# A change to a kernel

A Trainium2 kernel in raw Bass. Each change is traced through the code before it is run; then its result is given, and at the end why.

## The inputs

From the reference program:

~~~python
kernel_name = 'mk_conv_seq_d2_conv_nchw16_r2_356d16'
_drawn_inputs = setup_inputs
def setup_inputs(seed: int=0):
    np.random.seed(seed)
    _w = jnp.asarray
    def _rec_inputs():
        import jax
        import jax.numpy as jnp
        _gk = jax.random.key(seed)
        x = -7.109e-05 + 0.9999 * jax.random.normal(jax.random.fold_in(_gk, 1), (1, 16, 1024, 1024), jnp.float32)
        return x
    x = _rec_inputs()
    def _L0_conv_setup():
        import jax, jax.numpy as jnp
        import numpy as np
        EPS = 1e-06
        key = jax.random.key(seed)
        k0, k1, k2 = jax.random.split(key, 3)
        B, H, S, MW = (1, 16, 1024, 32)
        x = jax.random.normal(k0, (B, H, S, S), dtype=jnp.float32)
        W1 = jax.random.normal(k1, (1, MW), dtype=jnp.float32)
        b1 = jnp.zeros((MW,), dtype=jnp.float32)
        W2 = jax.random.normal(k2, (MW, H), dtype=jnp.float32) * (1.0 / np.sqrt(MW))
        b2 = jnp.zeros((H,), dtype=jnp.float32)
        c = jnp.float32(0.1)
        L_multiplier = jnp.float32(1.0)
        init_L = jnp.float32(512.0)
        return {'x': x, 'W1': W1, 'b1': b1, 'W2': W2, 'b2': b2, 'c': c, 'L_multiplier': L_multiplier, 'init_L': init_L}
    _L0_conv_all = _L0_conv_setup()
    _L0_conv_in = {k: v for k, v in _L0_conv_all.items() if k in ('W1', 'b1', 'W2', 'b2', 'c', 'L_multiplier', 'init_L')}
    del _L0_conv_all
    def _L1_conv_setup():
        import jax, jax.numpy as jnp
        import numpy as np
        B, N, T, S = (1, 16, 1024, 1024)
        G, I = (1, 2)
        M = N // G
        key = jax.random.key(seed)
        ks = jax.random.split(key, 8)
        return {'inputs': jax.random.normal(ks[0], (B, N, T, S), dtype=jnp.float32), 'qw1': jax.random.normal(ks[1], (B, T, G, I, M), dtype=jnp.float32) * 0.05, 'qw2': jax.random.normal(ks[2], (B, T, G, I, M), dtype=jnp.float32) * 0.05, 'kw1': jax.random.normal(ks[3], (B, S, G, I, M), dtype=jnp.float32) * 0.05, 'kw2': jax.random.normal(ks[4], (B, S, G, I, M), dtype=jnp.float32) * 0.05, 'qdd': jax.random.normal(ks[5], (B, T, G, M), dtype=jnp.float32) * 0.05, 'kdd': jax.random.normal(ks[6], (B, S, G, M), dtype=jnp.float32) * 0.05, 'w': jax.random.normal(ks[7], (G, M, M), dtype=jnp.float32) * 0.02}
    _L1_conv_all = _L1_conv_setup()
    _L1_conv_in = {k: v for k, v in _L1_conv_all.items() if k in ('qw1', 'qw2', 'kw1', 'kw2', 'qdd', 'kdd', 'w')}
    del _L1_conv_all
    return {'x': x, 'L0_conv_W1': _L0_conv_in['W1'], 'L0_conv_b1': _L0_conv_in['b1'], 'L0_conv_W2': _L0_conv_in['W2'], 'L0_conv_b2': _L0_conv_in['b2'], 'L0_conv_c': _L0_conv_in['c'], 'L0_conv_L_multiplier': _L0_conv_in['L_multiplier'], 'L0_conv_init_L': _L0_conv_in['init_L'], 'L1_conv_qw1': _L1_conv_in['qw1'], 'L1_conv_qw2': _L1_conv_in['qw2'], 'L1_conv_kw1': _L1_conv_in['kw1'], 'L1_conv_kw2': _L1_conv_in['kw2'], 'L1_conv_qdd': _L1_conv_in['qdd'], 'L1_conv_kdd': _L1_conv_in['kdd'], 'L1_conv_w': _L1_conv_in['w']}
def setup_inputs(seed=0):
    import zlib
    import numpy as np
    out = dict(_drawn_inputs(seed))
    spreads = {'L0_conv_b1': (0.0, 0.1), 'L0_conv_b2': (0.0, 0.1)}
    factors = {'L1_conv_qw1': 4.033, 'L1_conv_qw2': 4.011, 'L1_conv_kw1': 3.98, 'L1_conv_kw2': 3.996}
    for name, (base, spread) in spreads.items():
        noise = np.random.default_rng([zlib.crc32(name.encode()), seed]).standard_normal(out[name].shape)
        drawn = base * np.exp(spread * noise) if base else spread * noise
        out[name] = jnp.asarray(drawn.astype(out[name].dtype))
    for name, factor in factors.items():
        out[name] = (out[name] * factor).astype(out[name].dtype)
    return out
~~~

## The kernel

This version passes the check below.

~~~python
import concourse.bass as bass
from concourse import mybir
F32 = mybir.dt.float32
ALU = mybir.AluOpType
ACT = mybir.ActivationFunctionType
P = 128
H = 16
S = 1024
BLOCKS = P // H
W = S // BLOCKS
REGIONS = S // W
HID = 32
SLOTS = P // HID
ROWS = 8
COLS = ROWS * W
BANK = 512
CHUNK = 32
CHUNKS = W // CHUNK
LAG = CHUNK // ROWS
CATCH_UP = (8, 10, 12, 15)
RING = 4
PAIRS = CHUNK // (2 * ROWS)
TILES = W // ROWS
HALF = REGIONS // 2
SETUP_TILES = 2
TABLE = S + W - 1
DMA = 16
PER_CHUNK = BLOCKS * DMA
EPS = 1e-6
def build(nc, x, W1, b1, W2, b2, c, L_mult, init_L, qw1, qw2, kw1, kw2, qdd, kdd, w, out):
    a_mats = nc.dram_tensor("a_mats", (REGIONS, CHUNKS, H, H * CHUNK), F32, kind="Internal").ap()
    b_mats = nc.dram_tensor("b_mats", (BLOCKS, CHUNKS, H, H * CHUNK), F32, kind="Internal").ap()
    from contextlib import ExitStack
    with ExitStack() as ctx:
        def sb(name, shape):
            return ctx.enter_context(nc.sbuf_tensor(name, shape, F32))
        def sem(name):
            return ctx.enter_context(nc.semaphore(name))
        y = sb("y", [P, W, W])
        mixed = sb("mixed", [P, W, W])
        mats = sb("mats", [P, 2, P, CHUNK])
        x_last = sb("x_last", [P, CHUNK, W])
        hidden = sb("hidden", [P, RING, COLS])
        log_table = sb("log_table", [P, TABLE])
        row_scale = sb("row_scale", [P, S])
        w2_blocks = sb("w2_blocks", [P, 2, P])
        ident = sb("ident", [P, P])
        w1_col = sb("w1_col", [P, 1])
        b1_col = sb("b1_col", [P, 1])
        b2_col = sb("b2_col", [P, 2])
        relu_b1 = sb("relu_b1", [P, 1])
        zero_col = sb("zero_col", [P, 1])
        slot_col = sb("slot_col", [P, 1])
        c_col = sb("c_col", [P, 1])
        thr_col = sb("thr_col", [P, 3])
        a_inputs = sb("a_inputs", [P, 896])
        spare_b = mixed[:].rearrange("p t s -> p (t s)")
        spare_a = x_last[:].rearrange("p t s -> p (t s)")
        comp = {"a": spare_a[:, 0:2048], "b": spare_b[:, 0:2048]}
        term = {"a": spare_a[:, 2048:4096], "b": spare_b[:, 2048:4096]}
        turned = {"a": term["a"], "b": spare_b[:, 4096:6144]}
        first = {"a": a_inputs[:, 0:256], "b": spare_b[:, 6144:6400]}
        second = {"a": a_inputs[:, 256:512], "b": spare_b[:, 6400:6656]}
        diag = {"a": a_inputs[:, 512:640], "b": spare_b[:, 6656:6784]}
        w_eye = a_inputs[:, 640:896]
        main = ctx.enter_context(nc.psum_tensor("main", [P, 2, COLS], F32))
        bias = ctx.enter_context(nc.psum_tensor("bias", [P, 2, COLS], F32))
        weights_in = {"a": sem("weights_in_a"), "b": sem("weights_in_b")}
        consts_in = sem("consts_in")
        w2_in = sem("w2_in")
        w1_in = sem("w1_in")
        b2_in = sem("b2_in")
        zeroed = sem("zeroed")
        mats_zeroed = sem("mats_zeroed")
        indices_made = sem("indices_made")
        ident_made = sem("ident_made")
        dve_step = sem("dve_step")
        logs_wanted = sem("logs_wanted")
        logs_made = sem("logs_made")
        tables_made = sem("tables_made")
        comp_made = sem("comp_made")
        a_transposed = sem("a_transposed")
        a_turned = sem("a_turned")
        b_mats_out = sem("b_mats_out")
        a_mats_out = sem("a_mats_out")
        relu_b1_made = sem("relu_b1_made")
        const_bias_made = sem("const_bias_made")
        const_bias_read = sem("const_bias_read")
        x_in = [sem(f"x_in{i}") for i in range(CHUNKS)]
        mats_in = [sem(f"mats_in{i}") for i in range(2)]
        nd_ready = sem("nd_ready")
        nd_dve_ready = sem("nd_dve_ready")
        hidden_ready = sem("hidden_ready")
        hidden_used = sem("hidden_used")
        y_ready = sem("y_ready")
        main_ready = sem("main_ready")
        main_taken = sem("main_taken")
        out_done = sem("out_done")
        def region_tiles(k, T):
            return k * TILES + T
        def hidden_index(k, T, g, groups):
            if groups == 1:
                return k * TILES + T
            return (k - HALF) * (2 * TILES) + (HALF * TILES + g) + T * 2
        def hidden_slot(p, half, g, groups):
            return p * 2 + half if groups == 1 else 2 * half + g
        def nd_by_dve(T_half, g, groups):
            return groups == 2 and T_half == 1 and g == 1
        def nd_index(k, pair_of_tiles, T_half, g, groups):
            if groups == 1:
                return k * TILES + pair_of_tiles * 2 + T_half
            if nd_by_dve(T_half, g, groups):
                return (k - HALF) * (TILES // 2) + pair_of_tiles
            return (k - HALF) * (3 * TILES // 2) + pair_of_tiles * 3 + (HALF * TILES + 2 * T_half + g)
        def make_nd(eng, dst, t0, g):
            logs = log_table[:, bass.ds(t0 - SLOTS * W * g, ROWS)]
            scales = row_scale[:, bass.ds(t0, ROWS)]
            return eng.tensor_tensor(dst.rearrange("p (j s) -> p j s", j=ROWS),
                                     bass.AP(logs.tensor, logs.offset, [list(logs.ap[0]), [1, ROWS], [1, W]]),
                                     bass.AP(scales.tensor, scales.offset, [list(scales.ap[0]), [1, ROWS], [0, W]]),
                                     ALU.mult)
        def b_tile(k, T):
            return k * (2 * TILES) + (SETUP_TILES + T)
        def a_tile(k, T):
            return k * (2 * TILES) + (SETUP_TILES + TILES + T)
        def b_chunk(k, cc):
            return k * (2 * CHUNKS) + cc
        def a_chunk(k, cc):
            return k * (2 * CHUNKS) + (CHUNKS + cc)
        def tiles_before(chunk):
            return chunk * (2 * PAIRS) + SETUP_TILES
        def ring_use(chunk_of, k, cc):
            return k * CHUNKS + (chunk_of(0, cc) // 2 + 1)
        def wait(eng, semaphore, count):
            if not (isinstance(count, int) and count <= 0):
                eng.wait_ge(semaphore, count)
        def each_pair(eng, body, unrolled=False):
            if unrolled:
                for p in range(PAIRS):
                    body(p)
            else:
                with eng.Fori(0, PAIRS) as p:
                    body(p)
        def stages(eng, stage):
            stage(0, mix_a=False, groups=1)
            with eng.Fori(1, HALF) as k:
                stage(k, mix_a=True, groups=1)
            with eng.Fori(HALF, REGIONS) as k:
                stage(k, mix_a=True, groups=2)
            stage(REGIONS, mix_a=True, groups=0)
        def stage_steps(mix_a, groups):
            if not mix_a:
                return [(None, [T]) for T in range(TILES)]
            if not groups:
                return [(T, []) for T in range(TILES)]
            steps, done = [], 0
            for T in range(TILES):
                upto = T - LAG if T < TILES - len(CATCH_UP) else CATCH_UP[T - TILES + len(CATCH_UP)]
                steps.append((T, list(range(done, upto + 1))))
                done = max(done, upto + 1)
            return steps
        def rows(tile, first_row, n):
            return tile[:, bass.ds(first_row, n), :].rearrange("p t s -> p (t s)")
        def slot_of(ring, slot):
            return ring[:, bass.ds(slot, 1), :].rearrange("p o c -> p (o c)")
        block = ctx.enter_context(nc.Block())
        @block.sync
        def _(sp):
            def load_compact(part, v1, v2, vd):
                for dst, src in ((first[part], v1), (second[part], v2)):
                    sp.dma_start(dst.rearrange("p (b i) -> p b i", b=BLOCKS),
                                 src.rearrange("o (b p) g i m -> p (o b) (g i m)", p=P)).then_inc(weights_in[part], DMA)
                sp.dma_start(diag[part].rearrange("p (b m) -> p b m", b=BLOCKS),
                             vd.rearrange("o (b p) g m -> p (o b) (g m)", p=P)).then_inc(weights_in[part], DMA)
            def load_biases():
                for q in range(SLOTS):
                    part = slice(HID * q, HID * (q + 1))
                    sp.dma_start(w1_col[part, :], W1.rearrange("o m -> m o")).then_inc(w1_in, DMA)
                    sp.dma_start(b1_col[part, :], b1.rearrange("(m o) -> m o", o=1)).then_inc(w1_in, DMA)
            sp.dma_start(c_col[:], c.partition_broadcast(P)).then_inc(consts_in, DMA)
            sp.dma_start(thr_col[:, 0:1], L_mult.partition_broadcast(P)).then_inc(consts_in, DMA)
            sp.dma_start(thr_col[:, 1:2], init_L.partition_broadcast(P)).then_inc(consts_in, DMA)
            load_compact("b", kw1, kw2, kdd)
            load_biases()
            def load_x(k, cc):
                into = x_last[:] if cc == CHUNKS - 1 else y[:, cc * CHUNK:(cc + 1) * CHUNK, :]
                for b in range(BLOCKS):
                    sp.dma_start(into[H * b:H * (b + 1)],
                                 x[0, :, bass.ds(k * W + cc * CHUNK, CHUNK), b * W:(b + 1) * W]).then_inc(x_in[cc], DMA)
            def store(k, cc):
                sp.wait_ge(main_taken, tiles_before(a_chunk(k, cc) + 1))
                for b in range(BLOCKS):
                    sp.dma_start(out[0, :, bass.ds(k * W + cc * CHUNK, CHUNK), b * W:(b + 1) * W],
                                 mixed[H * b:H * (b + 1), cc * CHUNK:(cc + 1) * CHUNK, :]).then_inc(out_done, DMA)
            def load_mats(chunk_of, k, cc):
                wait(sp, main_ready, tiles_before(chunk_of(k, cc) - 1))
                slot = cc % 2
                for b in range(BLOCKS):
                    dst = mats[H * b:H * (b + 1), slot, H * b:H * (b + 1), :].rearrange("p n e -> p (n e)")
                    if chunk_of is b_chunk:
                        src = b_mats[b, cc]
                    else:
                        src = a_mats[bass.ds(k, 1), cc].rearrange("o m f -> (o m) f")
                    sp.dma_start(dst, src).then_inc(mats_in[slot], DMA)
            def save_mats(part, mat, taken, done):
                for half in range(2):
                    sp.wait_ge(taken, half + 1)
                    src = turned[part][:, half * COLS:(half + 1) * COLS].rearrange("p (j e) -> p j e", e=CHUNK)
                    dst = mat[:, :, half * (H // 2):(half + 1) * (H // 2), :].rearrange(
                        "b j m (n e) -> (m n) (b j) e", e=CHUNK)
                    sp.dma_start(dst, src).then_inc(done, DMA)
            def stage(k, mix_a, groups):
                if mix_a:
                    if groups:
                        sp.wait_ge(y_ready, region_tiles(k, 0))
                        load_x(k, CHUNKS - 1)
                    load_mats(a_chunk, k - 1, 0)
                    load_mats(a_chunk, k - 1, 1)
                else:
                    load_x(k, 0)
                    sp.wait_ge(zeroed, 2)
                    for q in range(SLOTS):
                        sp.dma_start(bass.AP(w2_blocks, HID * q * 2 * P + H * q, [[2 * P, HID], [P + P // 2, 2], [1, H]]),
                                     bass.AP(W2.tensor, W2.offset, [[H, HID], [0, 2], [1, H]])).then_inc(w2_in, DMA)
                    load_compact("a", qw1, qw2, qdd)
                    sp.dma_start(w_eye, w.rearrange("g m n -> g (m n)").partition_broadcast(P))\
                        .then_inc(weights_in["a"], DMA)
                    for b in range(BLOCKS):
                        sp.dma_start(b2_col[H * b:H * (b + 1), 0:1], b2.rearrange("(h o) -> h o", o=1)).then_inc(b2_in, DMA)
                    for cc in range(1, CHUNKS):
                        load_x(k, cc)
                    save_mats("b", b_mats, main_taken, b_mats_out)
                    sp.wait_ge(b_mats_out, 2 * DMA)
                    sp.wait_ge(mats_zeroed, 2)
                for cc in range(CHUNKS):
                    if mix_a:
                        if groups and cc < CHUNKS - 1:
                            sp.wait_ge(main_ready, tiles_before(a_chunk(k - 1, cc) + 1))
                            load_x(k, cc)
                        if cc + 2 < CHUNKS:
                            load_mats(a_chunk, k - 1, cc + 2)
                        elif groups:
                            load_mats(b_chunk, k, cc + 2 - CHUNKS)
                        store(k - 1, cc)
                    elif cc < 2:
                        load_mats(b_chunk, k, cc)
                if groups:
                    load_mats(b_chunk, k, 2)
                    if not mix_a:
                        save_mats("a", a_mats, a_turned, a_mats_out)
                    load_mats(b_chunk, k, 3)
                if not mix_a:
                    sp.wait_ge(a_mats_out, 2 * DMA)
            stages(sp, stage)
            sp.wait_ge(out_done, REGIONS * CHUNKS * PER_CHUNK)
        @block.gpsimd
        def _(pool):
            nc.gpsimd.iota(log_table[:], pattern=[[1, TABLE]], base=-(W - 1), channel_multiplier=0,
                           allow_small_or_imprecise_dtypes=True).then_inc(indices_made, 1)
            pool.wait_ge(indices_made, 1)
            for q in range(SLOTS):
                nc.gpsimd.iota(slot_col[HID * q:HID * (q + 1), :], pattern=[[1, 1]], base=W * q,
                               channel_multiplier=0, allow_small_or_imprecise_dtypes=True).then_inc(indices_made, 1)
            pool.wait_ge(indices_made, SLOTS + 1)
            nc.gpsimd.memset(ident[:], 0.0).then_inc(ident_made, 1)
            pool.wait_ge(ident_made, 1)
            nc.gpsimd.affine_select(out=ident[:], in_=ident[:], compare_op=ALU.not_equal, fill=1.0, base=0,
                                    pattern=[[-1, P]], channel_multiplier=1).then_inc(ident_made, 1)
            pool.wait_ge(ident_made, 2)
            pool.wait_ge(tables_made, 1)
            pool.wait_ge(logs_made, 2)
            def stage(k, mix_a, groups):
                if not groups:
                    return
                for cc in range(CHUNKS):
                    def pair(p):
                        for half in range(2):
                            T = p * 2 + (2 * PAIRS * cc + half)
                            for g in range(groups):
                                if nd_by_dve(half, g, groups):
                                    continue
                                wait(pool, hidden_used, hidden_index(k, T, g, groups) - (RING - 1))
                                make_nd(pool, slot_of(hidden, hidden_slot(p, half, g, groups)), k * W + T * ROWS, g)\
                                    .then_inc(nd_ready, 1)
                    each_pair(pool, pair, unrolled=(not mix_a and cc == 0))
            stages(pool, stage)
        @block.scalar
        def _(act):
            def zero_mats(slot):
                part = mats[:, slot].rearrange("p n e -> p (n e)")
                nc.scalar.activation(part, zero_col[:].to_broadcast([P, P * CHUNK]), ACT.Copy).then_inc(mats_zeroed, 1)
            act.wait_ge(zeroed, 1)
            zero_mats(0)
            act.wait_ge(logs_wanted, 1)
            nc.scalar.activation(row_scale[:], row_scale[:], ACT.Ln, bias=1.0, scale=c_col[:, 0:1]).then_inc(logs_made, 1)
            act.wait_ge(logs_wanted, 2)
            nc.scalar.activation(log_table[:], log_table[:], ACT.Ln, bias=1.0, scale=c_col[:, 0:1]).then_inc(logs_made, 1)
            act.wait_ge(w1_in, 2 * SLOTS * DMA)
            nc.scalar.activation(relu_b1[:], b1_col[:], ACT.Relu).then_inc(relu_b1_made, 1)
            zero_mats(1)
            def stage(k, mix_a, groups):
                if not groups:
                    return
                for cc in range(CHUNKS):
                    def pair(p):
                        for half in range(2):
                            T = p * 2 + (2 * PAIRS * cc + half)
                            for g in range(groups):
                                made = nd_index(k, p + PAIRS * cc, half, g, groups)
                                act.wait_ge(nd_dve_ready if nd_by_dve(half, g, groups) else nd_ready, made + 1)
                                tile = slot_of(hidden, hidden_slot(p, half, g, groups))
                                nc.scalar.activation(tile, tile, ACT.Relu, bias=b1_col[:, 0:1],
                                                     scale=w1_col[:, 0:1]).then_inc(hidden_ready, 1)
                    each_pair(act, pair, unrolled=(not mix_a and cc == 0))
                    if not mix_a and cc == 0:
                        for half in range(2):
                            act.wait_ge(main_ready, half + 1)
                            nc.scalar.activation(turned["b"][:, half * COLS:(half + 1) * COLS], slot_of(main, half),
                                                 ACT.Copy).then_inc(main_taken, 1)
                if mix_a:
                    act.wait_ge(out_done, k * (CHUNKS * PER_CHUNK))
                else:
                    act.wait_ge(b_mats_out, 2 * DMA)
                with act.Fori(0, TILES // 2) as p:
                    for half in range(2):
                        T = p * 2 + half
                        act.wait_ge(main_ready, b_tile(k, T) + 1)
                        nc.scalar.activation(mixed[:, :, bass.ds(T * ROWS, ROWS)],
                                             slot_of(main, half).rearrange("p (s t) -> p t s", s=ROWS),
                                             ACT.Copy).then_inc(main_taken, 1)
            stages(act, stage)
        @block.vector
        def _(dve):
            steps = [0]
            def step(instruction):
                steps[0] += 1
                instruction.then_inc(dve_step, 1)
                dve.wait_ge(dve_step, steps[0])
            def absolute(ap):
                return dve.scalar_tensor_tensor(out=ap, in0=ap, scalar=-1.0, in1=ap, op0=ALU.mult, op1=ALU.max)
            dve.memset(zero_col[:], 0.0).then_inc(zeroed, 1)
            dve.memset(w2_blocks[:], 0.0).then_inc(zeroed, 1)
            dve.wait_ge(consts_in, 3 * DMA)
            step(absolute(c_col[:]))
            step(dve.tensor_tensor(thr_col[:, 2:3], thr_col[:, 0:1], thr_col[:, 1:2], ALU.mult))
            step(absolute(thr_col[:, 2:3]))
            dve.wait_ge(indices_made, SLOTS + 1)
            step(dve.tensor_scalar(row_scale[:], log_table[:, W - 1:], thr_col[:, 2:3], None, ALU.max))
            dve.sem_inc(logs_wanted, 1)
            dve.tensor_scalar(log_table[:], log_table[:], slot_col[:, 0:1], 0.0, ALU.subtract, ALU.max)\
               .then_inc(logs_wanted, 1)
            def square(ap):
                return ap.rearrange("p (b m n) -> p b m n", b=BLOCKS, m=H)
            def rank_one(part, i, dst):
                shape = [P, BLOCKS, H, H]
                u = first[part].rearrange("p (b i m) -> p b i m", b=BLOCKS, i=2)[:, :, i, :]
                v = second[part].rearrange("p (b i m) -> p b i m", b=BLOCKS, i=2)[:, :, i, :]
                return dve.tensor_tensor(square(dst), u.unsqueeze(3).to_broadcast(shape),
                                         v.unsqueeze(2).to_broadcast(shape), ALU.mult)
            def diagonal(ap, blocks):
                return bass.AP(ap.tensor, ap.offset, [list(ap.ap[0]), [H * H, blocks], [H + 1, H]])
            def compact(part):
                dve.wait_ge(weights_in[part], DMA * (3 + (part == "a")))
                if part == "a":
                    eye = diagonal(w_eye, 1)
                    step(dve.tensor_scalar(eye, eye, 1.0, None, ALU.add))
                rank_one(part, 0, comp[part])
                step(rank_one(part, 1, term[part]))
                step(dve.tensor_tensor(comp[part], comp[part], term[part], ALU.add))
                if part == "a":
                    whole = comp[part].rearrange("p (b f) -> p b f", b=BLOCKS)
                    step(dve.tensor_tensor(whole, whole, w_eye.unsqueeze(1).to_broadcast([P, BLOCKS, H * H]), ALU.add))
                on = diagonal(comp[part], BLOCKS)
                dve.tensor_tensor(on, on, diag[part].rearrange("p (b m) -> p b m", b=BLOCKS), ALU.add)\
                   .then_inc(comp_made, 1)
            dve.wait_ge(logs_made, 1)
            step(dve.tensor_scalar(row_scale[:], row_scale[:], EPS, None, ALU.add))
            dve.reciprocal(row_scale[:], row_scale[:]).then_inc(tables_made, 1)
            compact("b")
            dve.wait_ge(b2_in, BLOCKS * DMA)
            step(dve.tensor_copy(b2_col[:, 1:2], b2_col[:, 0:1]))
            dve.wait_ge(const_bias_made, 1)
            dve.tensor_tensor(b2_col[P // 2:, 1:2], b2_col[P // 2:, 0:1], bias[P // 2:, 1, 0:1], ALU.add)\
               .then_inc(const_bias_read, 1)
            dve.wait_ge(const_bias_read, 1)
            def finish_tile(k, T, half):
                dve.wait_ge(main_taken, b_tile(k, TILES - 1) + 1)
                dve.wait_ge(main_ready, a_tile(k, T) + 1)
                dve.tensor_tensor(rows(mixed, T * ROWS, ROWS), slot_of(main, half), rows(mixed, T * ROWS, ROWS),
                                  ALU.add).then_inc(main_taken, 1)
            def add_bias(k, cc, T, half, groups):
                dve.wait_ge(x_in[cc], k * PER_CHUNK + PER_CHUNK)
                dve.wait_ge(hidden_used, hidden_index(k, T, groups - 1, groups) + 1)
                falling = bass.AP(bias, half * COLS + W - 1, [[2 * COLS, P], [W, ROWS], [-1, W]])
                y_rows = y[:, bass.ds(T * ROWS, ROWS), :]
                x_rows = x_last[:, bass.ds(T * ROWS - cc * CHUNK, ROWS), :] if cc == CHUNKS - 1 else y_rows
                dve.scalar_tensor_tensor(out=y_rows, in0=falling, scalar=b2_col[:, 2 - groups:3 - groups], in1=x_rows,
                                         op0=ALU.add, op1=ALU.add).then_inc(y_ready, 1)
            def stage(k, mix_a, groups):
                for a, biases in stage_steps(mix_a, groups):
                    for T in biases:
                        if groups == 2 and T % 2 == 0:
                            n = hidden_index(k, T + 1, 1, groups)
                            dve.wait_ge(hidden_used, n - (RING - 1))
                            make_nd(dve, hidden[:, 3, :], k * W + (T + 1) * ROWS, 1).then_inc(nd_dve_ready, 1)
                    if a is not None:
                        finish_tile(k - 1, a, a % 2)
                    for T in biases:
                        add_bias(k, T // (2 * PAIRS), T, T % 2, groups)
                if not mix_a:
                    compact("a")
                    for half in range(2):
                        dve.wait_ge(a_transposed, half + 1)
                        dve.tensor_copy(turned["a"][:, half * COLS:(half + 1) * COLS], slot_of(bias, half))\
                           .then_inc(a_turned, 1)
            stages(dve, stage)
        @block.tensor
        def _(pe):
            def transposes(part, psum, ready):
                pe.wait_ge(comp_made, 1 + (part == "a"))
                for half in range(2):
                    for b in range(BLOCKS):
                        at = (2 * b + half) * P
                        mm = pe.transpose(psum[:, half, b * P:(b + 1) * P], comp[part][:, at:at + P], ident[:])
                    mm.then_inc(ready, 1)
            pe.wait_ge(ident_made, 2)
            transposes("b", main, main_ready)
            pe.wait_ge(w2_in, SLOTS * DMA)
            pe.wait_ge(relu_b1_made, 1)
            for g in range(2):
                mm = pe.matmul(bias[:, 1, 0:1], w2_blocks[:, g, :], relu_b1[:, 0:1], start=(g == 0), stop=(g == 1))
            mm.then_inc(const_bias_made, 1)
            pe.wait_ge(const_bias_read, 1)
            def a_rows(k, cc, T, half, first_row):
                pe.wait_ge(main_taken, a_tile(k, T) - 1)
                for j in range(ROWS):
                    mm = pe.matmul(main[:, half, j * W:(j + 1) * W],
                                   mats[:, cc % 2, :, first_row + j], y[:, T * ROWS + j, :], start=True, stop=True)
                mm.then_inc(main_ready, 1)
            def bias_tile(k, T, groups):
                half, p = T % 2, T % (2 * PAIRS) // 2
                wait(pe, y_ready, region_tiles(k, T) - 1)
                pe.wait_ge(hidden_ready, hidden_index(k, T, groups - 1, groups) + 1)
                for at in range(0, COLS, BANK):
                    for g in range(groups):
                        part = slice(0, P) if groups == 1 else slice(P // 2 * g, P // 2 * (g + 1))
                        mm = pe.matmul(bias[part, half, at:at + BANK], w2_blocks[:, g, part],
                                       hidden[:, hidden_slot(p, half, g, groups), at:at + BANK],
                                       start=True, stop=True)
                        if at == COLS - BANK:
                            mm.then_inc(hidden_used, 1)
            def stage(k, mix_a, groups):
                for a, biases in stage_steps(mix_a, groups):
                    if a is not None:
                        cc = a // (2 * PAIRS)
                        if a % (2 * PAIRS) == 0:
                            pe.wait_ge(mats_in[cc % 2], ring_use(a_chunk, k - 1, cc) * PER_CHUNK)
                        a_rows(k - 1, cc, a, a % 2, a * ROWS - cc * CHUNK)
                    for T in biases:
                        bias_tile(k, T, groups)
                if not groups:
                    return
                pe.wait_ge(y_ready, region_tiles(k, TILES))
                for cc in range(CHUNKS):
                    pe.wait_ge(mats_in[cc % 2], ring_use(b_chunk, k, cc) * PER_CHUNK)
                    def columns(p):
                        for half in range(2):
                            T = p * 2 + (2 * PAIRS * cc + half)
                            pe.wait_ge(main_taken, b_tile(k, T) - 1)
                            for j in range(ROWS):
                                at = p * (2 * ROWS) + (half * ROWS + j)
                                mm = pe.matmul(main[:, half, j * W:(j + 1) * W], mats[:, cc % 2, :, at],
                                               y[:, :, cc * CHUNK + at],
                                               start=True, stop=True)
                            mm.then_inc(main_ready, 1)
                    each_pair(pe, columns, unrolled=True)
                    if not mix_a and cc == 1:
                        transposes("a", bias, a_transposed)
            stages(pe, stage)
_INS = ["x", "L0_conv_W1", "L0_conv_b1", "L0_conv_W2", "L0_conv_b2", "L0_conv_c", "L0_conv_L_multiplier",
        "L0_conv_init_L", "L1_conv_qw1", "L1_conv_qw2", "L1_conv_kw1", "L1_conv_kw2", "L1_conv_qdd", "L1_conv_kdd",
        "L1_conv_w"]
def kernel(**inputs):
    import numpy as np
    import concourse.bacc as bacc
    from concourse.bass_utils import run_bass_kernel_spmd
    nc = bacc.Bacc("TRN2", target_bir_lowering=False, num_devices=1)
    arrays, args = {}, []
    for name in _INS:
        a = np.ascontiguousarray(inputs[name])
        if a.ndim < 2 and a.size == 1:
            a = a.reshape(1, 1)
        arrays[f"in_{name}"] = a
        args.append(nc.dram_tensor(f"in_{name}", a.shape, mybir.dt.from_np(a.dtype), kind="ExternalInput").ap())
    result = nc.dram_tensor("out_mixed", (1, H, S, S), F32, kind="ExternalOutput").ap()
    build(nc, *args, result)
    r = run_bass_kernel_spmd(nc, [arrays], core_ids=[0])
    return r.results[0]["out_mixed"]
~~~

## The check

Each version is built for the chip and then run in the instruction-level simulator with its race detector on. The run must end, and the outputs must be finite and agree with the reference within bounds. A version can fail by a data race, a semaphore race, a deadlock, NaN or inf, wrong values, a read of memory that it has not written, or a refusal by the build. The simulator fills memory that was never written with NaN and refuses most reads of bytes that still belong to an earlier tile.

## Change 1, to the kernel above

~~~diff
--- before.py
+++ after.py
@@ -17,7 +17,7 @@
 CHUNK = 32
 CHUNKS = W // CHUNK
 LAG = CHUNK // ROWS
-CATCH_UP = (8, 10, 12, 15)
+CATCH_UP = (8, 9, 11, 13)
 RING = 4
 PAIRS = CHUNK // (2 * ROWS)
 TILES = W // ROWS
@@ -93,6 +93,7 @@
         hidden_ready = sem("hidden_ready")
         hidden_used = sem("hidden_used")
         y_ready = sem("y_ready")
+        y_const_ready = sem("y_const_ready")
         main_ready = sem("main_ready")
         main_taken = sem("main_taken")
         out_done = sem("out_done")
@@ -158,7 +159,9 @@
                 upto = T - LAG if T < TILES - len(CATCH_UP) else CATCH_UP[T - TILES + len(CATCH_UP)]
                 steps.append((T, list(range(done, upto + 1))))
                 done = max(done, upto + 1)
+            steps += [(None, [T]) for T in range(done, TILES)]
             return steps
+        low_half, high_half = slice(0, P // 2), slice(P // 2, P)
         def rows(tile, first_row, n):
             return tile[:, bass.ds(first_row, n), :].rearrange("p t s -> p (t s)")
         def slot_of(ring, slot):
@@ -212,7 +215,7 @@
             def stage(k, mix_a, groups):
                 if mix_a:
                     if groups:
-                        sp.wait_ge(y_ready, region_tiles(k, 0))
+                        sp.wait_ge(main_ready, b_tile(k - 1, 0) + 1)
                         load_x(k, CHUNKS - 1)
                     load_mats(a_chunk, k - 1, 0)
                     load_mats(a_chunk, k - 1, 1)
@@ -317,6 +320,15 @@
                             act.wait_ge(main_ready, half + 1)
                             nc.scalar.activation(turned["b"][:, half * COLS:(half + 1) * COLS], slot_of(main, half),
                                                  ACT.Copy).then_inc(main_taken, 1)
+                        act.wait_ge(const_bias_read, 1)
+                    if groups == 1:
+                        act.wait_ge(x_in[cc], k * PER_CHUNK + PER_CHUNK)
+                        if mix_a:
+                            act.wait_ge(main_ready, tiles_before(a_chunk(k - 1, cc) + 1))
+                        chunk = y[high_half, cc * CHUNK:(cc + 1) * CHUNK, :]
+                        x_chunk = x_last[high_half] if cc == CHUNKS - 1 else chunk
+                        nc.scalar.activation(chunk, x_chunk, ACT.Identity, bias=b2_col[high_half, 1:2])\
+                            .then_inc(y_const_ready, 1)
                 if mix_a:
                     act.wait_ge(out_done, k * (CHUNKS * PER_CHUNK))
                 else:
@@ -388,14 +400,25 @@
                 dve.wait_ge(main_ready, a_tile(k, T) + 1)
                 dve.tensor_tensor(rows(mixed, T * ROWS, ROWS), slot_of(main, half), rows(mixed, T * ROWS, ROWS),
                                   ALU.add).then_inc(main_taken, 1)
+            def falling(half, first_col, first_partition, partitions, n_rows):
+                return bass.AP(bias, first_partition * 2 * COLS + half * COLS + first_col + W - 1,
+                               [[2 * COLS, partitions], [W, n_rows], [-1, W]])
             def add_bias(k, cc, T, half, groups):
                 dve.wait_ge(x_in[cc], k * PER_CHUNK + PER_CHUNK)
                 dve.wait_ge(hidden_used, hidden_index(k, T, groups - 1, groups) + 1)
-                falling = bass.AP(bias, half * COLS + W - 1, [[2 * COLS, P], [W, ROWS], [-1, W]])
-                y_rows = y[:, bass.ds(T * ROWS, ROWS), :]
-                x_rows = x_last[:, bass.ds(T * ROWS - cc * CHUNK, ROWS), :] if cc == CHUNKS - 1 else y_rows
-                dve.scalar_tensor_tensor(out=y_rows, in0=falling, scalar=b2_col[:, 2 - groups:3 - groups], in1=x_rows,
-                                         op0=ALU.add, op1=ALU.add).then_inc(y_ready, 1)
+                x_of, first = (x_last, T * ROWS - cc * CHUNK) if cc == CHUNKS - 1 else (y, T * ROWS)
+                if groups == 2:
+                    dve.scalar_tensor_tensor(out=y[:, T * ROWS:(T + 1) * ROWS, :], in0=falling(half, 0, 0, P, ROWS),
+                                             scalar=b2_col[:, 0:1], in1=x_of[:, first:first + ROWS, :],
+                                             op0=ALU.add, op1=ALU.add).then_inc(y_ready, 1)
+                    return
+                for n in range(2):
+                    top = n * (ROWS // 2)
+                    add = dve.scalar_tensor_tensor(
+                        out=y[low_half, T * ROWS + top:T * ROWS + top + ROWS // 2, :],
+                        in0=falling(half, n * BANK, n * (P // 2), P // 2, ROWS // 2), scalar=b2_col[low_half, 0:1],
+                        in1=x_of[low_half, first + top:first + top + ROWS // 2, :], op0=ALU.add, op1=ALU.add)
+                add.then_inc(y_ready, 1)
             def stage(k, mix_a, groups):
                 for a, biases in stage_steps(mix_a, groups):
                     for T in biases:
@@ -443,8 +466,8 @@
                 pe.wait_ge(hidden_ready, hidden_index(k, T, groups - 1, groups) + 1)
                 for at in range(0, COLS, BANK):
                     for g in range(groups):
-                        part = slice(0, P) if groups == 1 else slice(P // 2 * g, P // 2 * (g + 1))
-                        mm = pe.matmul(bias[part, half, at:at + BANK], w2_blocks[:, g, part],
+                        into = low_half if (g if groups == 2 else at // BANK) == 0 else high_half
+                        mm = pe.matmul(bias[into, half, at:at + BANK], w2_blocks[:, g, P // 2 * g:P // 2 * (g + 1)],
                                        hidden[:, hidden_slot(p, half, g, groups), at:at + BANK],
                                        start=True, stop=True)
                         if at == COLS - BANK:
@@ -461,6 +484,8 @@
                 if not groups:
                     return
                 pe.wait_ge(y_ready, region_tiles(k, TILES))
+                if groups == 1:
+                    pe.wait_ge(y_const_ready, k * CHUNKS + CHUNKS)
                 for cc in range(CHUNKS):
                     pe.wait_ge(mats_in[cc % 2], ring_use(b_chunk, k, cc) * PER_CHUNK)
                     def columns(p):
~~~

### Trace

1. The hunks, in order.
 - `CATCH_UP` becomes (8, 9, 11, 13): bias tiles per step.
 - New semaphore `y_const_ready`.
 - `stage_steps` appends `(None, [T])` for leftover tiles; `low_half` and `high_half` name partitions 0-63 and 64-127.
 - SP: the wait before `load_x(k, CHUNKS - 1)` into `x_last` moves from `y_ready` to `main_ready`.
 - ACT: for `groups == 1`, each chunk gets an Identity pass from `y` or `x_last` to `y`, high half, with bias `b2_col[high_half, 1:2]`.
 - DVE: `falling` becomes a function; `add_bias` with one group makes two 64-partition adds into the low half.
 - PE `bias_tile`: with one group, bank 0 of a half goes to partitions 0-63 and bank 1 to 64-127, both from `w2_blocks[:, 0, 0:64]`.
 - PE `stage`: waits `y_const_ready` before the b product.

2. `stage_steps` for mix_a: T=4 gives [0], T=11 gives [7], T=12 gives [8], T=13 gives [9], T=14 gives [10, 11], T=15 gives [12, 13]; then (None,[14]) and (None,[15]). All 16 tiles appear once. DVE and PE both use the same list and both guard `a is not None`. For `groups=0` and for `not mix_a` the early returns are unchanged. Row safety: bias tile 13 writes y rows 104-111 after `finish_tile(k-1, 15)`, which waited for a tile 15 and so for a tile 13. Closed.

3. PE matmul meaning. The W2 load places group 0 at columns H*q, that is 0-63, and group 1 at 64-127. With one group, at=0 writes `bias[0:64, half, 0:512]` and at=512 writes `bias[64:128, half, 512:1024]`, each with group 0's 64 columns. So rows 0-3 of the tile lie in partitions 0-63 and rows 4-7 in partitions 64-127. The output start partition 64 with 64 columns is the shape that g=1 uses with two groups. `hidden_used` rises once, on at=512; matmuls complete in program order as the Trainium skill states for TensorE, so both banks are covered.

4. DVE reads. n=0: offset half*1024+127, 64 partitions, 4 rows. n=1: offset 64*2048+half*1024+512+127, pitch 2048, so it starts at partition 64, columns 512-1023. Each read matches what step 3 wrote. Is n=1 legal, with PSUM input at partition 64 and output at 0? The SBUF inputs `x_of[low_half]` and `b2_col[low_half]` both start at partition 0, so the rule about two SBUF inputs in different quadrants is met, and only one tensor input is PSUM. The skill's held model treats a differing start quadrant as a matter of timing. No refusal is shown. Rows: n=1 writes y rows T*8+4 to T*8+7, matching. `first` is a local of `add_bias`, so `rank_one` still sees the dictionary.
 The `y_ready` increment sits on the second add; VectorE is strict FIFO, so PE's reuse of the bias half is covered.

5. High half values. Blocks 4-7 hold s from 512 up, and regions 0-3 hold t below 512, so the clamped table gives 0 and the bias is W2 times relu(b1), plus b2. `b2_col[64:, 1:2]` holds exactly that. ACT waits `const_bias_read` >= 1 in stage 0 before the first use. The low half uses column 0, b2 alone, as column 1 had there. Correct.

6. Deadlock? In stage k of mix_a, ACT after the relus of chunk cc waits for a chunk cc of region k-1. cc=0: a tile 3, before bias 0, free. cc=1: a tile 7 comes in PE order after bias 2, whose relu is done. cc=2: a tile 11 follows bias 6; relus through 11 precede it on ACT. Then relus 12-15 run. Relu 15 needs nd 15, which waits `hidden_used` for tiles 0-11; bias 11 comes at a=14. cc=3: a tile 15 precedes bias 12 in its own step, and `x_in[3]` was issued early. `x_in[cc]` for cc<3 needs SP to pass store cc-1, which needs `finish_tile` of that chunk; those follow add_bias at most 6, available. Stage 0: relus 0-3 need no ring release, then `main_ready` 1, 2 and `const_bias_read` come from PE and DVE setup. No cycle.

7. SP's new wait: `main_ready` >= b_tile(k-1,0)+1, that is 3 for k=1. PE reaches that tile only after `y_ready` 16 and `y_const_ready` 4, so both readers of `x_last` in region k-1 are done before the reload. The ACT write to y chunk 3 waits for a tile 15 of k-1. Closed.

8. Other users of `x_last`. `spare_a = x_last[:].rearrange(...)` and `comp = {"a": spare_a[:, 0:2048], ...}`, `term["a"]` is 2048:4096: all 32*128 = 4096 columns, all 128 partitions. DVE's stage 0 ends with `if not mix_a: compact("a")`, whose `rank_one(part, 0, comp[part])` writes there. Before the change DVE itself read `x_last` on all partitions, so its own wait on `dve_step` at the eye step of `compact("a")` ordered it. Now the high half is read by ACT, `x_chunk = x_last[high_half] if cc == CHUNKS - 1 else chunk`. Does DVE wait for that read?

9. Waits on DVE between: `add_bias(0, 3, 15, ...)` waits `x_in[3]` >= 128 and `hidden_used` >= 16. `hidden_used` 16 implies relu of tile 15 on ACT, but the Identity pass of chunk 3 is issued after that relu. Then `compact("a")` waits only `weights_in["a"]` >= 64, loads that SP issued early; then the eye step waits on `dve_step`, DVE's own. `y_const_ready` is waited on by PE alone, after the biases, and PE's next signal to DVE is `a_transposed`, which itself needs `comp_made`. So nothing orders ACT's read of `x_last[64:128]` before DVE's write of `comp["a"]`.

10. Timing. The pass covers 32*128 = 4096 elements, about 3.4 µs at 0.833 ns each, starting right after relu 15. Meanwhile PE runs two matmuls, DVE two adds of 512 elements each, one small step, then starts `rank_one` on 2048 columns. The write can plausibly begin while ACT still reads. Overwritten x would also corrupt region 0's y rows 96-127, but the unordered pair itself is there on every schedule.

11. Remaining: `transposes("a", bias, ...)` runs after `y_ready` 16; fine. `a_mats_out` precedes the stage 1 reload of `x_last`; fine.

12. Weighing: the arithmetic, new semaphore and deadlock paths close. One fault stands: in stage 0, ACT's read of `x_last[high_half]` for chunk 3 against DVE's `rank_one` into `comp["a"]`, the same bytes, with no wait between. The forecast is that the race detector reports this before any value is compared.

Verdict before the run: it fails with a data race (chance of passing: 5 in 100).

### Result

The version failed with a data race.

~~~text
RaceCondition: Single-core race (core 0)
WRITE(x_last) without proper synchronization with prior op READ(x_last) which is Activation instruction #27, but this WRITE is only synchronized with Activation instructions through #26.
Prior Instruction I-2100 : ACT Activation wait:S[x_in3]>=128 out=[dt.float32@y_set+1060864:[[16384, 64], [1, 4096]]] in=[dt.float32@x_last_set+262144:[[4096, 64], [1, 4096]], dt.float32@b2_col_set+129:[[2, 64], [1, 1]], 1, 0] func=ActivationFunctionType.Identity  update:S[y_const_ready]++1
Current Instruction I-2677 : DVE TensorTensor wait:S[dve_step]>=9 out=[dt.float32@x_last_set:[[4096, 128], [1, 2048]]] in=[dt.float32@a_inputs_set:[[896, 128], [32, 8], [1, 16], [0, 16]], dt.float32@a_inputs_set+256:[[896, 128], [32, 8], [0, 16], [1, 16]]] op=AluOpType.mult 
~~~

## Trying a fix

Steps 8 and 9 found it: I-2100 is the chunk 3 Identity pass reading `x_last[high_half]`, I-2677 is `rank_one(part, 0, comp[part])` in `compact("a")`. The write is synchronized only through Activation #26; the read is #27. DVE must wait for the fourth `y_const_ready`.

~~~diff
--- before.py
+++ after.py
@@ -432,4 +432,5 @@
                         add_bias(k, T // (2 * PAIRS), T, T % 2, groups)
                 if not mix_a:
+                    dve.wait_ge(y_const_ready, CHUNKS)
                     compact("a")
                     for half in range(2):
~~~

The fourth increment is attached to the stage 0 chunk 3 pass, so both `rank_one` writes follow its read. That pass needs relu 15, `x_in[3]` and `const_bias_read`, none of which depends on `compact("a")`, so no cycle appears. Later increments come from ACT after the four counted ones. The remaining risk is a second fault hidden by this one in the looped regions, where steps 2, 6 and 7 appear to hold. Chance of passing: 88 in 100.

The patched version passed the check.

The pass confirms the missing wait and ends this race; the patched version was not run on a chip. The patch cures the fault and keeps every part of the change. It gives up the overlap of the Identity pass with the first steps of `compact("a")`. The `eye` step writes only `a_inputs` and need not wait, so the wait could also stand after it, before the first `rank_one`.

## Why change 1 failed

A write must be ordered after the completion of an earlier read of the same bytes on another engine, directly or through a chain of waits. The message shows that this order was missing, and the Trainium skill's architecture page calls unsynchronised access a real hazard. Before the change only DVE read x from `x_last`, so its own wait on `dve_step` in `compact("a")` ordered the overwrite. On a chip the pass, about 3.7 µs, could overlap the write; both walk the columns upward, so a later write that moves no faster stays behind. Harm is not shown.

The trace in hindsight. Steps 8 and 9 decided it: the alias of `x_last` and the absence of any DVE wait past the last Relu. Recounted: `x_in[3]` 128, `hidden_used` 16, `weights_in["a"]` 4 × 16 = 64, 4096 columns; all hold.

Step 10's "y rows 96-127" holds over both multiplies: `comp["a"]`, written by the first, covers 2048 of 4096 columns, rows 96-111; rows 112-127 are `term["a"]`, written by the next multiply, which was just as unordered against the Identity and is covered by the same wait.

Step 6's deadlock closure and the arithmetic of steps 3 to 5 are supported by the patched version, which passed with only the wait added. Step 10's overlap is an estimate that no run tested.

To carry over. When a read of a buffer moves from one engine to another, look for every alias of that buffer and check that each later writer is ordered after the new read's completion, by a wait on it or on something that itself follows it, since a wait on the old engine's own instructions no longer covers it.
